# Recurrent state storage in the attention scan: scan output, in-place product, chunk carry, and the depths of the vg, uu and zz rings

A Trainium2 kernel in raw Bass, reviewed for correctness before it was run.

## The reference

~~~python
import numpy as np
import jax
import jax.numpy as jnp
def _softmax(x, axis=-1):
    return jax.nn.softmax(x, axis=axis)
def _gelu(x):
    return jax.nn.gelu(x, approximate=True)
def _silu(x):
    return jax.nn.silu(x)
def _sigmoid(x):
    return jax.nn.sigmoid(x)
def _layernorm(x, axis=-1, eps=1e-05):
    m = jnp.mean(x, axis=axis, keepdims=True)
    v = jnp.var(x, axis=axis, keepdims=True)
    return (x - m) / jnp.sqrt(v + eps)
def _scatter_add(tgt, idx, src, axis=0):
    return tgt.at[idx].add(src)
def _segment_sum(src, seg, n):
    return jax.ops.segment_sum(src, seg, n)
kernel_name = 'mk_lm_tower_d1_tok_ids1024_r4_026ec1'
def setup_inputs(seed: int=0):
    np.random.seed(seed)
    _w = jnp.asarray
    def _rec_inputs():
        import jax
        import jax.numpy as jnp
        _rk = jax.random.key(seed)
        x = jax.random.randint(jax.random.fold_in(_rk, 1), (2, 1024), 0, 12564, jnp.int32)
        return x
    x = _rec_inputs()
    def _L0_tok_setup():
        import jax, jax.numpy as jnp
        import numpy as np
        VOCAB, DIM, N_DOM, EXP = (50257, 256, 8, 32)
        B, S = (4, 1024)
        key = jax.random.key(seed)
        k1, k2, k3, k4, k5, k6 = jax.random.split(key, 6)
        token_ids = jax.random.randint(k1, (B, S), 0, VOCAB, dtype=jnp.int32)
        dom = jax.random.randint(k2, (VOCAB,), 0, N_DOM, dtype=jnp.int32)
        routed = jax.random.uniform(k3, (VOCAB,)) < 0.2
        domain_map = jnp.where(routed, dom, jnp.int32(-1))
        emb_table = jax.random.normal(k4, (VOCAB, DIM), dtype=jnp.float32) * 0.02
        lim_e = 0.1 * np.sqrt(6.0 / (DIM + EXP))
        lim_p = 0.1 * np.sqrt(6.0 / (EXP + DIM))
        W_exp = jax.random.uniform(k5, (N_DOM, EXP, DIM), minval=-lim_e, maxval=lim_e, dtype=jnp.float32)
        W_proj = jax.random.uniform(k6, (N_DOM, DIM, EXP), minval=-lim_p, maxval=lim_p, dtype=jnp.float32)
        return {'token_ids': token_ids, 'domain_map': domain_map, 'emb_table': emb_table, 'W_exp': W_exp, 'W_proj': W_proj}
    _L0_tok_all = _L0_tok_setup()
    _L0_tok_in = {k: v for k, v in _L0_tok_all.items() if k in ('domain_map', 'emb_table', 'W_exp', 'W_proj')}
    del _L0_tok_all
    def _L0_attn_setup():
        import jax, jax.numpy as jnp
        import numpy as np
        import math
        B, L, D, H = (4, 1024, 256, 16)
        d = D // H
        def _stp_forward(x, Wqkv_w, Wqkv_b, out_w, out_b, W_static, Lambda_raw, Gamma):
            b, l, dm = x.shape
            scale = 1.0 / math.sqrt(d)
            qkv = x @ Wqkv_w.T + Wqkv_b
            qkv = qkv.reshape(b, l, 3, H, d)
            qkv = jnp.transpose(qkv, (2, 0, 3, 1, 4))
            q, k, v = (qkv[0], qkv[1], qkv[2])
            k = k * scale
            retention = 1.0 - jax.nn.sigmoid(Lambda_raw)
            qs = jnp.moveaxis(q, 2, 0)
            ks_ = jnp.moveaxis(k, 2, 0)
            vs = jnp.moveaxis(v, 2, 0)
            def step(state, qkv_t):
                q_t, k_t, v_t = qkv_t
                hebbian = jnp.einsum('bhi,bhj->bhij', v_t, k_t)
                state = retention[None] * state + Gamma[None] * hebbian
                y_t = jnp.einsum('bhij,bhj->bhi', W_static[None] + state, q_t)
                return (state, y_t)
            state0 = jnp.zeros((b, H, d, d), dtype=x.dtype)
            _, ys = jax.lax.scan(step, state0, (qs, ks_, vs))
            y = jnp.transpose(ys, (1, 0, 2, 3)).reshape(b, l, dm)
            return y @ out_w.T + out_b
        key = jax.random.key(seed)
        ks = jax.random.split(key, 8)
        s = 0.02
        x = jax.random.normal(ks[0], (B, L, D), dtype=jnp.float32)
        Wqkv_w = jax.random.normal(ks[1], (3 * D, D), dtype=jnp.float32) * s
        Wqkv_b = jnp.zeros((3 * D,), dtype=jnp.float32)
        out_w = jax.random.normal(ks[2], (D, D), dtype=jnp.float32) * s
        out_b = jnp.zeros((D,), dtype=jnp.float32)
        W_static = jax.random.normal(ks[3], (H, d, d), dtype=jnp.float32) * s
        Lambda_raw = jax.random.uniform(ks[4], (H, d, d), dtype=jnp.float32, minval=-3.0, maxval=3.0)
        g = 0.5 / math.sqrt(d)
        Gamma = jax.random.uniform(ks[5], (H, d, d), dtype=jnp.float32, minval=-g, maxval=g)
        return {'x': x, 'Wqkv_w': Wqkv_w, 'Wqkv_b': Wqkv_b, 'out_w': out_w, 'out_b': out_b, 'W_static': W_static, 'Lambda_raw': Lambda_raw, 'Gamma': Gamma}
    _L0_attn_all = _L0_attn_setup()
    _L0_attn_in = {k: v for k, v in _L0_attn_all.items() if k in ('Wqkv_w', 'Wqkv_b', 'out_w', 'out_b', 'W_static', 'Lambda_raw', 'Gamma')}
    del _L0_attn_all
    def _L0_ffn_setup():
        import jax, jax.numpy as jnp
        import numpy as np
        QMAX = 127.0
        EPS = 1e-08
        def _quantize_per_token(x):
            amax = jnp.clip(jnp.max(jnp.abs(x), axis=-1, keepdims=True), EPS, None)
            scale = amax / QMAX
            x_q = jnp.clip(jnp.round(x / scale), -128, 127)
            return (x_q, scale)
        def _quantize_per_channel(w):
            amax = jnp.clip(jnp.max(jnp.abs(w), axis=-1, keepdims=True), EPS, None)
            scale = amax / QMAX
            w_q = jnp.clip(jnp.round(w / scale), -128, 127)
            return (w_q, scale)
        key = jax.random.key(seed)
        k1, k2, k3 = jax.random.split(key, 3)
        B, S, DIN, DOUT = (8, 1024, 256, 256)
        x = jax.random.normal(k1, (B, S, DIN), dtype=jnp.float32)
        weight = jax.random.normal(k2, (DOUT, DIN), dtype=jnp.float32) * 0.02
        bias = jax.random.normal(k3, (DOUT,), dtype=jnp.float32)
        return {'x': x, 'weight': weight, 'bias': bias}
    _L0_ffn_all = _L0_ffn_setup()
    _L0_ffn_in = {k: v for k, v in _L0_ffn_all.items() if k in ('weight', 'bias')}
    del _L0_ffn_all
    return {'x': x, 'L0_tok_domain_map': _L0_tok_in['domain_map'], 'L0_tok_emb_table': _L0_tok_in['emb_table'], 'L0_tok_W_exp': _L0_tok_in['W_exp'], 'L0_tok_W_proj': _L0_tok_in['W_proj'], 'L0_attn_Wqkv_w': _L0_attn_in['Wqkv_w'], 'L0_attn_Wqkv_b': _L0_attn_in['Wqkv_b'], 'L0_attn_out_w': _L0_attn_in['out_w'], 'L0_attn_out_b': _L0_attn_in['out_b'], 'L0_attn_W_static': _L0_attn_in['W_static'], 'L0_attn_Lambda_raw': _L0_attn_in['Lambda_raw'], 'L0_attn_Gamma': _L0_attn_in['Gamma'], 'L0_ffn_weight': _L0_ffn_in['weight'], 'L0_ffn_bias': _L0_ffn_in['bias']}
def reference(x, L0_tok_domain_map, L0_tok_emb_table, L0_tok_W_exp, L0_tok_W_proj, L0_attn_Wqkv_w, L0_attn_Wqkv_b, L0_attn_out_w, L0_attn_out_b, L0_attn_W_static, L0_attn_Lambda_raw, L0_attn_Gamma, L0_ffn_weight, L0_ffn_bias):
    import jax
    import jax.numpy as jnp
    def _L0_tok_ref(token_ids, domain_map, emb_table, W_exp, W_proj):
        import jax, jax.numpy as jnp
        import numpy as np
        VOCAB, DIM, N_DOM, EXP = (50257, 256, 8, 32)
        B, S = (4, 1024)
        base = emb_table[token_ids]
        dom = domain_map[token_ids]
        out = base
        n_domains = W_exp.shape[0]
        for d in range(n_domains):
            mask = (dom == d)[..., None].astype(base.dtype)
            expanded = jnp.einsum('bsd,ed->bse', base, W_exp[d])
            corr = jnp.einsum('bse,de->bsd', expanded, W_proj[d])
            out = out + 0.1 * corr * mask
        return out
    def _L0_attn_ref(x, Wqkv_w, Wqkv_b, out_w, out_b, W_static, Lambda_raw, Gamma):
        import jax, jax.numpy as jnp
        import numpy as np
        import math
        B, L, D, H = (4, 1024, 256, 16)
        d = D // H
        def _stp_forward(x, Wqkv_w, Wqkv_b, out_w, out_b, W_static, Lambda_raw, Gamma):
            b, l, dm = x.shape
            scale = 1.0 / math.sqrt(d)
            qkv = x @ Wqkv_w.T + Wqkv_b
            qkv = qkv.reshape(b, l, 3, H, d)
            qkv = jnp.transpose(qkv, (2, 0, 3, 1, 4))
            q, k, v = (qkv[0], qkv[1], qkv[2])
            k = k * scale
            retention = 1.0 - jax.nn.sigmoid(Lambda_raw)
            qs = jnp.moveaxis(q, 2, 0)
            ks_ = jnp.moveaxis(k, 2, 0)
            vs = jnp.moveaxis(v, 2, 0)
            def step(state, qkv_t):
                q_t, k_t, v_t = qkv_t
                hebbian = jnp.einsum('bhi,bhj->bhij', v_t, k_t)
                state = retention[None] * state + Gamma[None] * hebbian
                y_t = jnp.einsum('bhij,bhj->bhi', W_static[None] + state, q_t)
                return (state, y_t)
            state0 = jnp.zeros((b, H, d, d), dtype=x.dtype)
            _, ys = jax.lax.scan(step, state0, (qs, ks_, vs))
            y = jnp.transpose(ys, (1, 0, 2, 3)).reshape(b, l, dm)
            return y @ out_w.T + out_b
        return _stp_forward(x, Wqkv_w, Wqkv_b, out_w, out_b, W_static, Lambda_raw, Gamma)
    def _L0_ffn_ref(x, weight, bias):
        import jax, jax.numpy as jnp
        import numpy as np
        QMAX = 127.0
        EPS = 1e-08
        def _quantize_per_token(x):
            amax = jnp.clip(jnp.max(jnp.abs(x), axis=-1, keepdims=True), EPS, None)
            scale = amax / QMAX
            x_q = jnp.clip(jnp.round(x / scale), -128, 127)
            return (x_q, scale)
        def _quantize_per_channel(w):
            amax = jnp.clip(jnp.max(jnp.abs(w), axis=-1, keepdims=True), EPS, None)
            scale = amax / QMAX
            w_q = jnp.clip(jnp.round(w / scale), -128, 127)
            return (w_q, scale)
        B, S, DIN = x.shape
        w_q, w_scale = _quantize_per_channel(weight.astype(jnp.float32))
        x_flat = x.reshape(-1, DIN).astype(jnp.float32)
        x_q, x_scale = _quantize_per_token(x_flat)
        out = jnp.matmul(x_q, w_q.T) * x_scale * w_scale.T
        out = out.reshape(B, S, -1) + bias
        return out.astype(x.dtype)
    h = _L0_tok_ref(x, L0_tok_domain_map, L0_tok_emb_table, L0_tok_W_exp, L0_tok_W_proj)
    h = h + _L0_attn_ref(_layernorm(h, axis=-1), L0_attn_Wqkv_w, L0_attn_Wqkv_b, L0_attn_out_w, L0_attn_out_b, L0_attn_W_static, L0_attn_Lambda_raw, L0_attn_Gamma)
    h = h + _L0_ffn_ref(_layernorm(h, axis=-1), L0_ffn_weight, L0_ffn_bias)
    return h
_drawn_inputs = setup_inputs
def setup_inputs(seed=0):
    import zlib
    import numpy as np
    out = dict(_drawn_inputs(seed))
    spreads = {'L0_attn_Wqkv_b': (0.0, 0.8), 'L0_attn_out_b': (0.0, 2.0)}
    factors = {'L0_tok_W_exp': 56.125,
     'L0_tok_W_proj': 57.013,
     'L0_attn_Lambda_raw': 8.0,
     'L0_attn_Gamma': 8.0,
     'L0_attn_W_static': 64.0,
     'L0_ffn_weight': 5.826}
    for name, (base, spread) in spreads.items():
        noise = np.random.default_rng([zlib.crc32(name.encode()), seed]).standard_normal(out[name].shape)
        drawn = base * np.exp(spread * noise) if base else spread * noise
        out[name] = jnp.asarray(drawn.astype(out[name].dtype))
    for name, factor in factors.items():
        out[name] = (out[name] * factor).astype(out[name].dtype)
    return out
~~~

## The kernel before

This version passed the check below.

~~~python
from contextlib import ExitStack
import numpy as np
import concourse.bass as bass
from concourse import mybir
from concourse.alu_op_type import AluOpType as ALU
F32 = mybir.dt.float32
BF16 = mybir.dt.bfloat16
I32 = mybir.dt.int32
ACT = mybir.ActivationFunctionType
AX = mybir.AxisListType
P = 128
BATCH, SEQ, DIM, HEADS, HD = 2, 1024, 256, 16, 16
TOKENS = BATCH * SEQ
NTILE = TOKENS // P
T = 512
TT = T // P
NC = TOKENS // T
KD = DIM // P
HG = HEADS * HD // P
UNITS = HG * HD
NB = 4
NA = HD // NB
PARTS = 3
NDOM, EXP = 8, 32
ROUND = 12582912.0
QMAX, QEPS, LNEPS = 127.0, 1e-8, 1e-5
LAG = 8
LEAD = 4
NVR, NVG, NU, NZ = 2, 4, 4, 8
FRONT, BACK, OWN = 1, -1, 0
PE_PLAN = [(0, OWN, "q", 1), (5, BACK, "attn", 0), (5.5, BACK, "attn", 1), (7, FRONT, "base_t", 0),
           (7.5, FRONT, "base_t", 1), (8.5, FRONT, "expand", 0), (9.2, FRONT, "expand", 1), (10, BACK, "xq_t", 0),
           (10.5, BACK, "xq_t", 1), (12, BACK, "ffn", 0), (12.5, BACK, "ffn", 1), (13, FRONT, "masked_t", 0),
           (13.5, FRONT, "masked_t", 1), (14.5, FRONT, "corr", 0), (15.2, FRONT, "corr", 1), (18, FRONT, "xhat_t", 0),
           (18.5, FRONT, "xhat_t", 1), (19.5, FRONT, "v", 0), (20.1, FRONT, "v", 1), (21, FRONT, "v_less", 0), (21.2, FRONT, "v_less", 1), (22, FRONT, "v_less2", 0),
           (22.2, FRONT, "v_less2", 1), (22.5, FRONT, "k", 0), (23.5, FRONT, "k", 1), (24.5, FRONT, "q", 0)]
ACT_PLAN = [(1, OWN, "q", 1), (4, BACK, "y", 1), (5.5, BACK, "attn", 0), (6, BACK, "attn", 1), (6.4, BACK, "sqrt2", 0), (6.8, BACK, "sqrt2", 1), (7.3, BACK, "xhat2", 0), (7.7, BACK, "xhat2", 1),
            (7.5, FRONT, "base_t", 0), (8, FRONT, "base_t", 1), (9, BACK, "quant", 0), (9.4, BACK, "quant", 1), (10.5, BACK, "xq_t", 0),
            (11, BACK, "xq_t", 1), (13.8, FRONT, "masked_t", 0), (14.2, FRONT, "masked_t", 1),
            (15, FRONT, "corr", 0), (15.6, FRONT, "corr", 1), (16.4, FRONT, "sqrt1", 0), (16.8, FRONT, "sqrt1", 1), (17.3, FRONT, "xhat", 0), (17.7, FRONT, "xhat", 1), (18.5, FRONT, "xhat_t", 0),
            (19, FRONT, "xhat_t", 1), (20, OWN, "y", 0), (20.4, FRONT, "v_hi", 0), (21, FRONT, "v_hi", 1),
            (21.5, FRONT, "v_mid", 0), (22, FRONT, "v_mid", 1), (22.5, FRONT, "v_lo", 0), (23, FRONT, "v_lo", 1), (23.2, FRONT, "k", 0), (24.4, FRONT, "k", 1),
            (25.5, FRONT, "q", 0)]
DVE_PLAN = [(6, BACK, "stat2", 0), (6.3, BACK, "stat2", 1), (7, BACK, "rstd2", 0), (7.4, BACK, "rstd2", 1), (8, BACK, "amax", 0), (8.4, BACK, "amax", 1),
            (9.3, FRONT, "mask", 0), (9.8, FRONT, "mask", 1), (13, BACK, "out", 0), (13.4, BACK, "out", 1),
            (15.2, FRONT, "stat1", 0), (16, FRONT, "stat1", 1), (17, FRONT, "rstd1", 0), (17.4, FRONT, "rstd1", 1)]
POOL_PLAN = [(-30, FRONT, "gather", 0), (-29, FRONT, "gather", 1), (-28, FRONT, "gather", 2), (-27, FRONT, "gather", 3), (-25, FRONT, "domain", 0), (-24, FRONT, "domain", 1), (-23, FRONT, "domain", 2), (-22, FRONT, "domain", 3), (9, BACK, "bias", 0)]
PE_SETUP = [(5, "w_t", 0), (5.5, "w_t", 1)]
ACT_SETUP = [(10, "bo_hi", 0), (12, "bo_mid", 0), (14, "bo_lo", 0), (4, "w_round", 0), (6, "w_hi", 0), (9, "w_mid", 0)]
DVE_SETUP = [(11, "bo_less", 0), (13, "bo_less2", 0), (3, "w_amax", 0), (5, "w_deq", 0), (7, "w_res", 0), (10, "w_lo", 0)]
def calendar(plan, setup, lead):
    at = {}
    for phase in range(-1, NC + 1):
        for tau, kind, name, half in plan:
            c = phase + kind
            if 0 <= c < NC:
                when = tau + phase * UNITS + lead
                at.setdefault(int(when // 1), []).append((when, name, c, half))
    for tau, name, half in setup:
        at.setdefault(int(tau + lead), []).append((tau + lead, name, 0, half))
    return {slot: [entry[1:] for entry in sorted(todo)] for slot, todo in at.items()}
def tower_kernel(nc, ids, domain_map, table, w_exp, w_proj, w_q, w_k, w_v, b_q, b_k, b_v, w_o, b_o,
                 static, lam, gam, w_f, b_f, dom_of_col, ident, first_rows, sel_v, sel_y, out):
    pe_at = calendar(PE_PLAN, PE_SETUP, LEAD)
    act_at = calendar(ACT_PLAN, ACT_SETUP, LEAD)
    dve_at = calendar(DVE_PLAN, DVE_SETUP, 0)
    pool_at = calendar(POOL_PLAN, [], 0)
    SLOTS = range(-3 * UNITS, (NC + 1) * UNITS)
    uses = [key for slot in SLOTS for key in pe_at.get(slot, []) if not key[0].startswith("v_less")]
    use = {key: (n % 2, n // 2) for n, key in enumerate(uses)}
    def unit(g):
        c, n = divmod(g, UNITS)
        hg, m = divmod(n, HD)
        return c, n, hg, m % NA, m // NA
    with ExitStack() as ctx:
        def sb(name, shape, dt=F32):
            return ctx.enter_context(nc.sbuf_tensor(name, shape, dt))
        def ps(name, shape, dt=F32):
            return ctx.enter_context(nc.psum_tensor(name, shape, dt))
        def sem(name):
            return ctx.enter_context(nc.semaphore(name))
        ids_sb = sb("ids_sb", [P, NTILE], I32)
        wexp = sb("wexp", [P, KD, NDOM * EXP])
        wproj = sb("wproj", [P, KD, DIM])
        wq = sb("wq", [P, KD, DIM])
        wk = sb("wk", [P, KD, DIM])
        wv = sb("wv", [P, KD, DIM])
        wo = sb("wo", [P, HG, DIM])
        wf = sb("wf", [P, KD, DIM])
        wf_parts = sb("wf_parts", [P, PARTS, KD, DIM], BF16)
        bq = sb("bq", [P, HG])
        bk = sb("bk", [P, HG])
        bk4 = sb("bk4", [P, HG])
        bv = sb("bv", [P, HG])
        bo = sb("bo", [P, DIM])
        bf = sb("bf", [P, DIM])
        wst = sb("wst", [P, HG, P])
        lam_sb = sb("lam_sb", [P, UNITS])
        gam_sb = sb("gam_sb", [P, UNITS])
        domcol = sb("domcol", [P, NDOM * EXP])
        idf = sb("idf", [P, P])
        idb = sb("idb", [P, P], BF16)
        rows32 = sb("rows32", [PARTS * 32, P])
        rows = sb("rows", [PARTS * 32, P], BF16)
        bo_part = sb("bo_part", [P, PARTS - 1, DIM], BF16)
        bo_rows = sb("bo_rows", [PARTS * 32, DIM], BF16)
        neg_idb = sb("neg_idb", [P, P], BF16)
        selv32 = sb("selv32", [P, NB, P])
        selv = sb("selv", [P, NB, P], BF16)
        sely = sb("sely", [P, NB, 32])
        rnd = sb("rnd", [P, 1])
        rnd_neg = sb("rnd_neg", [P, 1])
        dom_i = sb("dom_i", [P, NTILE], I32)
        dom_f = sb("dom_f", [P, NTILE])
        tok = sb("tok", [P, NTILE, DIM])
        emb_t = sb("emb_t", [P, KD, T])
        act_t = sb("act_t", [P, KD, T])
        masked = sb("masked", [P, TT, DIM])
        tmp_f = sb("tmp_f", [P, TT, DIM])
        tmp_b = sb("tmp_b", [P, TT, DIM])
        xq = sb("xq", [P, TT, DIM], BF16)
        xq_t = sb("xq_t", [P, KD, T], BF16)
        kk = sb("kk", [P, 2, HG, T])
        q_sb = sb("q_sb", [P, HG, T])
        v_part = [sb(f"v_part{p}", [P, HG, T], BF16) for p in range(PARTS)]
        v_rows = sb("v_rows", [PARTS * 32, 2, HG, NA, T], BF16)
        y_t = sb("y_t", [P, HG, T])
        vg = sb("vg", [P, NVG, T])
        uu = sb("uu", [P, NU, T])
        state = sb("state", [P, UNITS, T])
        zz = sb("zz", [P, NZ, T])
        bn = sb("bn", [P, 2, TT, 6])
        mv = sb("mv", [P, 2, TT, 2])
        ve = sb("ve", [P, 2, TT])
        sd = sb("sd", [P, 2, TT])
        nr = sb("nr", [P, 2, 4, TT])
        rstd = sb("rstd", [P, 2, TT])
        nmr = sb("nmr", [P, 2, TT])
        am = sb("am", [P, TT])
        xs = sb("xs", [P, TT])
        xinv = sb("xinv", [P, TT])
        wam = sb("wam", [P, KD])
        ws = sb("ws", [P, KD])
        winv = sb("winv", [P, KD])
        vr_ps = ps("vr_ps", [P, NVR, T])
        q_ps = ps("q_ps", [P, HG, T])
        y_ps = ps("y_ps", [P, T])
        scr = ps("scr", [P, 2, T])
        r_ps = ps("r_ps", [P, T])
        scr_two = [scr[:, i, :].rearrange("p (b d) -> p b d", b=2) for i in range(2)]
        scr_bf = [scr[:, i, 0:T // 2].bitcast(BF16).rearrange("p (k t) -> p k t", k=KD) for i in range(2)]
        s_ids = sem("s_ids")
        s_w_tok, s_w_tok2, s_w_qkv, s_w_unit, s_w_back = (sem(n) for n in ("s_w_tok", "s_w_tok2", "s_w_qkv", "s_w_unit", "s_w_back"))
        s_base = [[sem(f"s_base{c}_{h}") for h in range(2)] for c in range(NC)]
        s_dom = [sem(f"s_dom{c}") for c in range(NC)]
        s_const = sem("s_const")
        s_cast = sem("s_cast")
        s_sig = sem("s_sig")
        s_ret = sem("s_ret")
        s_full = [sem("s_full0"), sem("s_full1")]
        s_free = [sem("s_free0"), sem("s_free1")]
        s_var = [sem("s_var1"), sem("s_var2")]
        s_sqrt = [sem("s_sqrt1"), sem("s_sqrt2")]
        s_rstd = [sem("s_rstd1"), sem("s_rstd2")]
        s_xhat = [sem("s_xhat1"), sem("s_xhat2")]
        s_vleft = [sem("s_vleft0"), sem("s_vleft1")]
        s_vpart = [sem("s_vhi"), sem("s_vmid")]
        s_vrows = [sem(f"s_vrows{p}") for p in range(PARTS)]
        s_amax = sem("s_amax")
        s_round = sem("s_round")
        s_xq = sem("s_xq")
        s_h2b = sem("s_h2b")
        s_stored = sem("s_stored")
        s_vr = sem("s_vr")
        s_vg = sem("s_vg")
        s_u = sem("s_u")
        s_scan = sem("s_scan")
        s_z = sem("s_z")
        s_y = sem("s_y")
        s_yt = sem("s_yt")
        s_bo = sem("s_bo")
        s_wq = sem("s_wq")
        s_dve = sem("s_dve")
        def filled(eng, name, c, h):
            bank, before = use[name, c, h]
            eng.wait_ge(s_full[bank], before + 1)
            return bank
        def taken(eng, name, c, h):
            bank, before = use[name, c, h]
            eng.wait_ge(s_free[bank], before + 1)
        block = ctx.enter_context(nc.Block())
        @block.sync
        def _(sp):
            sp.dma_start(ids_sb[:], ids).then_inc(s_ids, 16)
            for dst, src in ((idf, ident), (wexp, w_exp), (domcol, dom_of_col)):
                sp.dma_start(dst[:], src).then_inc(s_w_tok, 16)
            sp.dma_start(wproj[:], w_proj).then_inc(s_w_tok2, 16)
            for dst, src in ((wv, w_v), (bv, b_v), (wk, w_k), (bk, b_k), (wq, w_q), (bq, b_q)):
                sp.dma_start(dst[:], src).then_inc(s_w_qkv, 16)
            for dst, src in ((lam_sb, lam), (gam_sb, gam), (wst, static), (selv32, sel_v), (sely, sel_y)):
                sp.dma_start(dst[:], src).then_inc(s_w_unit, 16)
            for dst, src in ((wf, w_f), (wo, w_o), (bo, b_o), (rows32, first_rows), (bf, b_f)):
                sp.dma_start(dst[:], src).then_inc(s_w_back, 16)
            out_v = out.rearrange("b (c t p) d -> (b c) p t d", c=2 * SEQ // T, p=P)
            def move_v(c):
                if c >= 2:
                    sp.wait_ge(s_vr, UNITS * (c - 1))
                for p in range(PARTS):
                    if p < PARTS - 1:
                        sp.wait_ge(s_vpart[p], HG * (c + 1))
                    else:
                        taken(sp, "v", c, 0)
                        taken(sp, "v", c, 1)
                    for a in range(NA):
                        sp.dma_start(v_rows[32 * p:32 * p + 32, c % 2, :, a, :],
                                     v_part[p][32 * a:32 * a + 32, :, :]).then_inc(s_vrows[p], 16)
            def store(c):
                for h in range(2):
                    taken(sp, "ffn", c, h)
                    sp.dma_start(out_v[2 * c + h], tok[:, TT * c + 2 * h:TT * c + 2 * h + 2, :]).then_inc(s_stored, 16)
            move_v(0)
            for c in range(1, NC):
                if c >= 2:
                    store(c - 2)
                move_v(c)
            store(NC - 2)
            store(NC - 1)
            sp.wait_ge(s_stored, 16 * 2 * NC)
        @block.gpsimd
        def _(pool):
            pool.wait_ge(s_ids, 16)
            def gather(c, t):
                ix = bass.IndirectOffsetOnAxis(ap=ids_sb[:, TT * c + t:TT * c + t + 1], axis=0)
                pool.indirect_dma_start(tok[:, TT * c + t, :], None, table, ix).then_inc(s_base[c][t // 2], 16)
            def domain(c, t):
                ix = bass.IndirectOffsetOnAxis(ap=ids_sb[:, TT * c + t:TT * c + t + 1], axis=0)
                pool.indirect_dma_start(dom_i[:, TT * c + t:TT * c + t + 1], None, domain_map, ix)\
                    .then_inc(s_dom[c], 16)
            def bias(c, _):
                pool.wait_ge(s_xhat[1], 2 * c + 2)
                if c == 0:
                    pool.wait_ge(s_w_back, 80)
                h = tok[:, TT * c:TT * c + TT, :]
                pool.tensor_tensor(h, h, bf[:].rearrange("p (o d) -> p o d", o=1).to_broadcast([P, TT, DIM]),
                                   ALU.add).then_inc(s_h2b, 1)
            stage = {"gather": gather, "domain": domain, "bias": bias}
            for slot in SLOTS:
                if 0 <= slot < NC * UNITS:
                    c, n, hg, a, b = unit(slot)
                    if n == 0:
                        taken(pool, "k", c, 0)
                        taken(pool, "k", c, 1)
                    pool.wait_ge(s_vg, slot + 1)
                    if slot >= NU:
                        pool.wait_ge(s_scan, slot - NU + 1)
                    pool.tensor_tensor(uu[:, slot % NU, :], vg[:, slot % NVG, :], kk[:, c % 2, hg, :],
                                       ALU.mult).then_inc(s_u, 1)
                for name, c, h in pool_at.get(slot, []):
                    stage[name](c, h)
        @block.scalar
        def _(act):
            act.wait_ge(s_w_tok, 48)
            act.activation(idb[:], idf[:], ACT.Copy).then_inc(s_cast, 1)
            act.wait_ge(s_w_unit, 80)
            act.activation(lam_sb[:], lam_sb[:], ACT.Sigmoid).then_inc(s_sig, 1)
            act.activation(selv[:], selv32[:], ACT.Copy)
            act.activation(neg_idb[:], idf[:], ACT.Copy, scale=-1.0).then_inc(s_cast, 1)
            act.wait_ge(s_w_tok2, 16)
            act.activation(wproj[:], wproj[:], ACT.Copy, scale=0.1).then_inc(s_cast, 1)
            act.wait_ge(s_w_qkv, 96)
            act.activation(bk4[:], bk[:], ACT.Copy, scale=0.25).then_inc(s_cast, 1)
            act.wait_ge(s_cast, 4)
            def evacuate(name, dst, reader):
                def step(c, h):
                    bank = filled(act, name, c, h)
                    if c >= 1 and reader:
                        filled(act, reader[0], c - 1, h if reader[1] is None else reader[1])
                    act.activation(dst[:, :, T // 2 * h:T // 2 * (h + 1)], scr_two[bank], ACT.Copy)\
                       .then_inc(s_free[bank], 1)
                return step
            def residual(name):
                def step(c, h):
                    bank = filled(act, name, c, h)
                    act.activation(tok[:, TT * c + 2 * h:TT * c + 2 * h + 2, :], scr_two[bank], ACT.Copy)\
                       .then_inc(s_free[bank], 1)
                return step
            def q(c, hg):
                bank = filled(act, "q", c, hg)
                if c >= 1:
                    act.wait_ge(s_y, (UNITS * (c - 1) + HD * (hg + 1)) // NA)
                act.activation(q_sb[:, hg, :], scr[:, bank, :], ACT.Identity, bias=bq[:, hg:hg + 1])
                act.activation(q_ps[:, hg, :], scr[:, bank, :], ACT.Identity, bias=bq[:, hg:hg + 1])\
                   .then_inc(s_free[bank], 1)
            def v_part_of(p):
                def step(c, hg):
                    bank = filled(act, "v", c, hg)
                    if p:
                        act.wait_ge(s_vleft[p - 1], HG * c + hg + 1)
                    if c >= 1 and hg == 0:
                        act.wait_ge(s_vrows[p], 16 * NA * c)
                        if c == 1:
                            act.wait_ge(s_vr, HD)
                    act.activation(v_part[p][:, hg, :], scr[:, bank, :], ACT.Identity, bias=bv[:, hg:hg + 1])\
                       .then_inc(s_free[bank] if p == PARTS - 1 else s_vpart[p], 1)
                return step
            def k(c, hg):
                bank = filled(act, "k", c, hg)
                if c >= 2:
                    act.wait_ge(s_u, UNITS * (c - 1))
                act.activation(kk[:, c % 2, hg, :], scr[:, bank, :], ACT.Identity, bias=bk4[:, hg:hg + 1],
                               scale=HD ** -0.5).then_inc(s_free[bank], 1)
            def y(c, hg):
                act.wait_ge(s_y, (UNITS * c + HD * (hg + 1)) // NA)
                if c >= 1:
                    filled(act, "attn", c - 1, 1)
                act.activation(y_t[:, hg, :], y_ps[:], ACT.Copy).then_inc(s_yt, 1)
            def sqrt(n):
                def step(c, h):
                    act.wait_ge(s_var[n], 2 * c + h + 1)
                    two = slice(2 * h, 2 * h + 2)
                    act.activation(sd[:, n, two], ve[:, n, two], ACT.Sqrt).then_inc(s_sqrt[n], 1)
                return step
            def xhat(n, dst):
                def step(c, h):
                    if n == 0 and c >= 1:
                        filled(act, "xhat_t", c - 1, h)
                    act.wait_ge(s_rstd[n], 2 * c + h + 1)
                    for t in (2 * h, 2 * h + 1):
                        last = act.activation(dst[:, t, :], tok[:, TT * c + t, :], ACT.Identity,
                                              bias=nmr[:, n, t:t + 1], scale=rstd[:, n, t:t + 1])
                    last.then_inc(s_xhat[n], 1)
                return step
            def quant(c, h):
                act.wait_ge(s_amax, 2 * c + h + 1)
                for t in (2 * h, 2 * h + 1):
                    last = act.activation(tmp_b[:, t, :], tmp_b[:, t, :], ACT.Identity, bias=rnd[:],
                                          scale=xinv[:, t:t + 1])
                last.then_inc(s_round, 1)
                act.wait_ge(s_round, 2 * c + h + 1)
                if c >= 1:
                    filled(act, "xq_t", c - 1, h)
                two = slice(2 * h, 2 * h + 2)
                act.activation(xq[:, two, :], tmp_b[:, two, :], ACT.Identity, bias=rnd_neg[:]).then_inc(s_xq, 1)
            def xq_evac(c, h):
                bank = filled(act, "xq_t", c, h)
                if c >= 1:
                    filled(act, "ffn", c - 1, h)
                act.activation(xq_t[:, :, T // 2 * h:T // 2 * (h + 1)], scr_bf[bank], ACT.Copy)\
                   .then_inc(s_free[bank], 1)
            def bo_hi(*_):
                act.wait_ge(s_w_back, 80)
                act.activation(rows[:], rows32[:], ACT.Copy)
                act.activation(bo_part[:, 0, :], bo[:], ACT.Copy).then_inc(s_bo, 1)
            def bo_mid(*_):
                act.wait_ge(s_bo, 2)
                act.activation(bo_rows[0:32, :], bo_part[0:32, 0, :], ACT.Copy)
                act.activation(bo_rows[32:64, :], bo[32:64, :], ACT.Copy)
                act.activation(bo_part[:, 1, :], bo[:], ACT.Copy).then_inc(s_bo, 1)
            def bo_lo(*_):
                act.wait_ge(s_bo, 4)
                act.activation(bo_rows[64:96, :], bo[64:96, :], ACT.Copy).then_inc(s_bo, 1)
            def w_round(*_):
                act.wait_ge(s_wq, 1)
                for k_ in range(KD):
                    last = act.activation(wf[:, k_, :], wf[:, k_, :], ACT.Identity, bias=rnd[:],
                                          scale=winv[:, k_:k_ + 1])
                last.then_inc(s_wq, 1)
            def w_hi(*_):
                for k_ in range(KD):
                    bank = filled(act, "w_t", 0, k_)
                    last = act.activation(wf_parts[:, 0, k_, :], scr[:, bank, 0:DIM], ACT.Copy)
                last.then_inc(s_wq, 1)
            def w_mid(*_):
                taken(act, "w_t", 0, 0)
                taken(act, "w_t", 0, 1)
                act.activation(wf_parts[:, 1], wf[:], ACT.Copy).then_inc(s_wq, 1)
            stage = {"base_t": evacuate("base_t", emb_t, ("corr", None)), "masked_t": evacuate("masked_t", emb_t, None),
                     "xhat_t": evacuate("xhat_t", act_t, ("q", 1)),
                     "corr": residual("corr"), "attn": residual("attn"),
                     "q": q, "v_hi": v_part_of(0), "v_mid": v_part_of(1), "v_lo": v_part_of(2), "k": k, "y": y, "sqrt1": sqrt(0),
                     "sqrt2": sqrt(1), "xhat": xhat(0, tmp_f), "xhat2": xhat(1, tmp_b), "quant": quant,
                     "xq_t": xq_evac, "w_round": w_round, "bo_hi": bo_hi, "bo_mid": bo_mid, "bo_lo": bo_lo, "w_hi": w_hi, "w_mid": w_mid}
            for slot in SLOTS:
                if 0 <= slot < NC * UNITS:
                    act.wait_ge(s_vr, slot + 1)
                    if slot >= NVG:
                        act.wait_ge(s_u, slot - NVG + 1)
                    n = slot % UNITS
                    act.activation(vg[:, slot % NVG, :], vr_ps[:, slot % NVR, :], ACT.Copy,
                                   scale=gam_sb[:, n:n + 1]).then_inc(s_vg, 1)
                for name, c, h in act_at.get(slot, []):
                    stage[name](c, h)
        @block.vector
        def _(dve):
            chain = [0]
            def link(ins):
                chain[0] += 1
                ins.then_inc(s_dve, 1)
                dve.wait_ge(s_dve, chain[0])
            dve.memset(rnd[:], ROUND)
            dve.memset(rnd_neg[:], -ROUND).then_inc(s_const, 1)
            dve.wait_ge(s_sig, 1)
            dve.tensor_scalar(r_ps[:, 0:UNITS], lam_sb[:], -1.0, 1.0, ALU.mult, ALU.add).then_inc(s_ret, 1)
            def mask(c, h):
                if h == 0:
                    dve.wait_ge(s_dom[c], 16 * TT)
                    link(dve.tensor_copy(dom_f[:, TT * c:TT * c + TT], dom_i[:, TT * c:TT * c + TT]))
                bank = filled(dve, "expand", c, h)
                if c >= 1:
                    filled(dve, "masked_t", c - 1, h)
                for i in range(2):
                    t = 2 * h + i
                    last = dve.scalar_tensor_tensor(masked[:, t, :], domcol[:], dom_f[:, TT * c + t:TT * c + t + 1],
                                                    scr_two[bank][:, i, :], ALU.is_equal, ALU.mult)
                last.then_inc(s_free[bank], 1)
            def stats(n, name):
                def step(c, h):
                    taken(dve, name, c, h)
                    for t in (2 * h, 2 * h + 1):
                        last = dve.bn_stats(bn[:, n, t, :], tok[:, TT * c + t, :])
                    link(last)
                    for t in (2 * h, 2 * h + 1):
                        last = dve.bn_aggr(mv[:, n, t, :], bn[:, n, t, :])
                    link(last)
                    two = slice(2 * h, 2 * h + 2)
                    dve.tensor_scalar(ve[:, n, two], mv[:, n, two, 1], LNEPS, None, ALU.add).then_inc(s_var[n], 1)
                return step
            def rsqrt(n):
                def step(c, h):
                    dve.wait_ge(s_sqrt[n], 2 * c + h + 1)
                    two = slice(2 * h, 2 * h + 2)
                    r0, sq, vs, fix = (nr[:, n, i, two] for i in range(4))
                    link(dve.reciprocal(r0, sd[:, n, two]))
                    link(dve.tensor_tensor(sq, r0, r0, ALU.mult))
                    link(dve.tensor_tensor(vs, sq, ve[:, n, two], ALU.mult))
                    link(dve.tensor_scalar(fix, vs, -0.5, 1.5, ALU.mult, ALU.add))
                    link(dve.tensor_tensor(rstd[:, n, two], r0, fix, ALU.mult))
                    dve.scalar_tensor_tensor(nmr[:, n, two], mv[:, n, two, 0], -1.0, rstd[:, n, two], ALU.mult,
                                             ALU.mult).then_inc(s_rstd[n], 1)
                return step
            def amax(c, h):
                dve.wait_ge(s_xhat[1], 2 * c + h + 1)
                two = slice(2 * h, 2 * h + 2)
                link(dve.tensor_reduce(am[:, two], tmp_b[:, two, :], AX.X, ALU.max, apply_absolute_value=True))
                link(dve.tensor_scalar(xs[:, two], am[:, two], QEPS, 1.0 / QMAX, ALU.max, ALU.mult))
                dve.reciprocal(xinv[:, two], xs[:, two]).then_inc(s_amax, 1)
            def finish(c, h):
                bank = filled(dve, "ffn", c, h)
                if h == 0:
                    dve.wait_ge(s_h2b, c + 1)
                for i in range(2):
                    t = 2 * h + i
                    x = tok[:, TT * c + t, :]
                    last = dve.scalar_tensor_tensor(x, scr_two[bank][:, i, :], xs[:, t:t + 1], x, ALU.mult, ALU.add)
                last.then_inc(s_free[bank], 1)
            def bo_less(*_):
                dve.wait_ge(s_bo, 1)
                dve.tensor_tensor(bo[:], bo[:], bo_part[:, 0, :], ALU.subtract).then_inc(s_bo, 1)
            def bo_less2(*_):
                dve.wait_ge(s_bo, 3)
                dve.tensor_tensor(bo[:], bo[:], bo_part[:, 1, :], ALU.subtract).then_inc(s_bo, 1)
            def w_amax(*_):
                dve.wait_ge(s_w_back, 80)
                link(dve.tensor_reduce(wam[:], wf[:], AX.X, ALU.max, apply_absolute_value=True))
                link(dve.tensor_scalar(ws[:], wam[:], QEPS, 1.0 / QMAX, ALU.max, ALU.mult))
                dve.reciprocal(winv[:], ws[:]).then_inc(s_wq, 1)
            def w_deq(*_):
                dve.wait_ge(s_wq, 2)
                for k_ in range(KD):
                    last = dve.tensor_scalar(wf[:, k_, :], wf[:, k_, :], -ROUND, ws[:, k_:k_ + 1], ALU.add, ALU.mult)
                last.then_inc(s_wq, 1)
            def w_res(*_):
                dve.wait_ge(s_wq, 4)
                for k_ in range(KD):
                    bank = filled(dve, "w_t", 0, k_)
                    dve.tensor_tensor(wf[:, k_, :], scr[:, bank, 0:DIM], wf_parts[:, 0, k_, :], ALU.subtract)\
                       .then_inc(s_free[bank], 1)
            def w_lo(*_):
                dve.wait_ge(s_wq, 5)
                dve.tensor_tensor(wf_parts[:, 2], wf[:], wf_parts[:, 1], ALU.subtract).then_inc(s_wq, 1)
            def scan(g):
                c, n, hg, a, b = unit(g)
                dve.wait_ge(s_u, g + 1)
                start = 0.0 if c % (SEQ // T) == 0 else state[:, n, T - 1:T]
                dve.tensor_tensor_scan(state[:, n, :], r_ps[:, n:n + 1].to_broadcast([P, T]), uu[:, g % NU, :],
                                       start, ALU.mult, ALU.add).then_inc(s_scan, 1)
            def product(g):
                c, n, hg, a, b = unit(g)
                if n % HD == 0:
                    taken(dve, "q", c, hg)
                dve.wait_ge(s_scan, g + 2)
                if g >= NZ:
                    dve.wait_ge(s_y, (g + 1 - NZ) // NA + 1)
                q = q_ps[:, hg, :].rearrange("p (o t) -> p o t", o=1).to_broadcast([P, 2, T])
                dve.tensor_tensor(zz[:, g % NZ:g % NZ + 2, :], state[:, n:n + 2, :], q, ALU.mult).then_inc(s_z, 1)
            stage = {"mask": mask, "stat1": stats(0, "corr"), "rstd1": rsqrt(0), "stat2": stats(1, "attn"),
                     "rstd2": rsqrt(1), "amax": amax, "out": finish, "w_amax": w_amax, "bo_less": bo_less, "bo_less2": bo_less2, "w_deq": w_deq,
                     "w_res": w_res, "w_lo": w_lo}
            dve.wait_ge(s_w_tok, 48)
            for slot in SLOTS:
                if 0 <= slot < NC * UNITS:
                    if slot == 0:
                        dve.wait_ge(s_ret, 1)
                    scan(slot)
                if 2 < slot <= NC * UNITS + 1 and slot % 2:
                    product(slot - 3)
                for name, c, h in dve_at.get(slot, []):
                    stage[name](c, h)
        @block.tensor
        def _(pe):
            def scratch(name, c, h):
                bank, before = use[name, c, h]
                if before:
                    pe.wait_ge(s_free[bank], before)
                return bank
            def transposes(name, src, wait, ident_, view):
                def step(c, h):
                    bank = scratch(name, c, h)
                    wait(c, h)
                    for i in range(2):
                        for k_ in range(KD):
                            last = pe.transpose(view[bank][:, k_, P * i:P * i + P],
                                                src(c, 2 * h + i)[:, P * k_:P * k_ + P], ident_[:])
                    last.then_inc(s_full[bank], 1)
                return step
            def token_major(name, weight):
                def step(c, h):
                    bank = scratch(name, c, h)
                    if (name, c, h) == ("corr", 0, 0):
                        pe.wait_ge(s_cast, 3)
                    for i in range(2):
                        t = 2 * h + i
                        for k_ in range(KD):
                            last = pe.matmul(scr_two[bank][:, i, :], emb_t[:, k_, P * t:P * t + P], weight[:, k_, :],
                                             start=(k_ == 0), stop=(k_ == KD - 1 and name == "expand"))
                        if name == "corr":
                            last = pe.matmul(scr_two[bank][:, i, :], idf[:], tok[:, TT * c + t, :], start=False, stop=True)
                    last.then_inc(s_full[bank], 1)
                return step
            def channel_major(name, weight):
                def step(c, hg):
                    bank = scratch(name, c, hg)
                    if c == 0:
                        pe.wait_ge(s_w_qkv, 96)
                    for k_ in range(KD):
                        last = pe.matmul(scr[:, bank, :], weight[:, k_, P * hg:P * hg + P], act_t[:, k_, :],
                                         start=(k_ == 0), stop=(k_ == KD - 1))
                    last.then_inc(s_full[bank], 1)
                return step
            def v(c, hg):
                bank = scratch("v", c, hg)
                if c == 0:
                    pe.wait_ge(s_w_qkv, 96)
                for k_ in range(KD):
                    last = pe.matmul(scr[:, bank, :], wv[:, k_, P * hg:P * hg + P], act_t[:, k_, :],
                                     start=(k_ == 0), stop=(k_ == KD - 1))
                last.then_inc(s_full[bank], 1)
            def v_less(p):
                def step(c, hg):
                    bank, _ = use["v", c, hg]
                    pe.wait_ge(s_vpart[p], HG * c + hg + 1)
                    pe.matmul(scr[:, bank, :], neg_idb[:], v_part[p][:, hg, :], start=False, stop=True,
                              skip_group_check=True).then_inc(s_vleft[p], 1)
                return step
            def attn(c, h):
                bank = scratch("attn", c, h)
                pe.wait_ge(s_yt, HG * (c + 1))
                if c == 0:
                    pe.wait_ge(s_w_back, 80)
                    pe.wait_ge(s_bo, 5)
                for i in range(2):
                    t = 2 * h + i
                    x = scr_two[bank][:, i, :]
                    pe.matmul(x, rows[:], bo_rows[:], start=True, stop=False)
                    pe.matmul(x, idf[:], tok[:, TT * c + t, :], start=False, stop=False)
                    for hg in range(HG):
                        last = pe.matmul(x, y_t[:, hg, P * t:P * t + P], wo[:, hg, :],
                                         start=False, stop=(hg == HG - 1))
                last.then_inc(s_full[bank], 1)
            def ffn(c, h):
                bank = scratch("ffn", c, h)
                if c == 0:
                    pe.wait_ge(s_wq, 6)
                taken(pe, "xq_t", c, h)
                for i in range(2):
                    t = 2 * h + i
                    for n in range(PARTS * KD):
                        p, k_ = n // KD, n % KD
                        last = pe.matmul(scr_two[bank][:, i, :], xq_t[:, k_, P * t:P * t + P], wf_parts[:, p, k_, :],
                                         start=(n == 0), stop=(n == PARTS * KD - 1))
                last.then_inc(s_full[bank], 1)
            def w_t(_, k_):
                bank = scratch("w_t", 0, k_)
                pe.wait_ge(s_wq, 3)
                for o in range(KD):
                    last = pe.transpose(scr[:, bank, P * o:P * o + P], wf[:, o, P * k_:P * k_ + P], idf[:])
                last.then_inc(s_full[bank], 1)
            stage = {"base_t": transposes("base_t", lambda c, t: tok[:, TT * c + t, :],
                                          lambda c, h: pe.wait_ge(s_base[c][h], 16 * 2), idf, scr_two),
                     "expand": token_major("expand", wexp),
                     "masked_t": transposes("masked_t", lambda c, t: masked[:, t, :],
                                            lambda c, h: taken(pe, "expand", c, h), idf, scr_two),
                     "corr": token_major("corr", wproj),
                     "xhat_t": transposes("xhat_t", lambda c, t: tmp_f[:, t, :],
                                          lambda c, h: pe.wait_ge(s_xhat[0], 2 * c + h + 1), idf, scr_two),
                     "v": v, "v_less": v_less(0), "v_less2": v_less(1), "k": channel_major("k", wk), "q": channel_major("q", wq),
                     "xq_t": transposes("xq_t", lambda c, t: xq[:, t, :], lambda c, h: pe.wait_ge(s_xq, 2 * c + h + 1),
                                        idb, scr_bf),
                     "attn": attn, "ffn": ffn, "w_t": w_t}
            operand = {"expand": "base_t", "corr": "masked_t", "v": "xhat_t", "k": "xhat_t", "q": "xhat_t"}
            def spread(g):
                c, n, hg, a, b = unit(g)
                if n % HD == 0 and g > 0:
                    for p in range(PARTS):
                        pe.wait_ge(s_vrows[p], 16 * NA * (c + 1))
                if g >= NVR:
                    pe.wait_ge(s_vg, g - NVR + 1)
                if g < HD:
                    if g == 0:
                        taken(pe, "v", 0, 0)
                    rows_a = slice(32 * a, 32 * a + 32)
                    for p in range(PARTS):
                        last = pe.matmul(vr_ps[:, g % NVR, :], selv[rows_a, b, :], v_part[p][rows_a, 0, :],
                                         start=(p == 0), stop=(p == PARTS - 1))
                    last.then_inc(s_vr, 1)
                    return
                pe.matmul(vr_ps[:, g % NVR, :], selv[0:PARTS * 32, b, :], v_rows[:, c % 2, hg, a, :], start=True, stop=True)\
                  .then_inc(s_vr, 1)
            def collect(g):
                c, n, hg, a, b = unit(g)
                if n % HD == 0 and g > 0:
                    pe.wait_ge(s_yt, g // HD)
                if b == 0:
                    taken(pe, "q", c, hg)
                    pe.matmul(y_ps[:], wst[:, hg, :], q_sb[:, hg, :], start=True, stop=True)
                pe.wait_ge(s_z, (g + NA) // 2)
                for a in range(NA):
                    last = pe.matmul(y_ps[32 * a:32 * a + 32, :], sely[:, b, :], zz[:, (g + a) % NZ, :],
                                     start=False, stop=True, skip_group_check=True)
                last.then_inc(s_y, 1)
            pe.wait_ge(s_w_tok, 48)
            for slot in SLOTS:
                if slot == 0:
                    pe.wait_ge(s_cast, 4)
                if 0 <= slot < NC * UNITS:
                    spread(slot)
                g = slot - LAG - NA + 1
                if g >= 0 and g % NA == 0 and g < NC * UNITS:
                    collect(g)
                for name, c, h in pe_at.get(slot, []):
                    if name in ("v", "k", "q"):
                        taken(pe, operand[name], c, 0)
                        taken(pe, operand[name], c, 1)
                    elif name in operand:
                        taken(pe, operand[name], c, h)
                    stage[name](c, h)
def kernel(**inputs):
    import concourse.bacc as _bacc
    from concourse.bass_utils import run_bass_kernel_spmd as _run
    def halves(m):
        return m.reshape(KD, P, -1).transpose(1, 0, 2)
    g = {k: np.asarray(v) for k, v in inputs.items()}
    rows = np.arange(DIM).reshape(HG, P // HD, NA, NB).transpose(0, 2, 1, 3).reshape(-1)
    w_qkv, b_qkv = g["L0_attn_Wqkv_w"], g["L0_attn_Wqkv_b"]
    def per_unit(m):
        m = m.reshape(HG, P // HD, NA, NB, HD).transpose(1, 4, 0, 3, 2)
        return m.reshape(P, UNITS)
    h8 = np.arange(P) // HD
    sel_v = np.zeros((NA, P // HD, NB, NB, P), np.float32)
    sel_y = np.zeros((P, NB, P // HD, NB), np.float32)
    for b in range(NB):
        for h in range(P // HD):
            sel_v[:, h, b, b, h8 == h] = 1.0
            sel_y[h8 == h, b, h, b] = 1.0
    first_rows = np.zeros((PARTS * 32, P), np.float32)
    first_rows[::32] = 1.0
    static = np.zeros((P // HD, HD, HG, NA, P // HD, NB), np.float32)
    w = g["L0_attn_W_static"].reshape(HG, P // HD, NA, NB, HD)
    for h in range(P // HD):
        static[h, :, :, :, h, :] = w[:, h].transpose(3, 0, 1, 2)
    static = static.reshape(P, HG, P)
    arrays = {
        "ids": g["x"].reshape(NTILE, P).T,
        "domain_map": g["L0_tok_domain_map"].reshape(-1, 1),
        "table": g["L0_tok_emb_table"],
        "w_exp": halves(g["L0_tok_W_exp"].reshape(NDOM * EXP, DIM).T),
        "w_proj": halves(g["L0_tok_W_proj"].transpose(0, 2, 1).reshape(NDOM * EXP, DIM)),
        "w_q": halves(w_qkv[:DIM].T),
        "w_k": halves(w_qkv[DIM:2 * DIM].T),
        "w_v": halves(w_qkv[2 * DIM:][rows].T),
        "b_q": b_qkv[:DIM].reshape(HG, P).T,
        "b_k": b_qkv[DIM:2 * DIM].reshape(HG, P).T,
        "b_v": b_qkv[2 * DIM:][rows].reshape(HG, P).T,
        "w_o": halves(g["L0_attn_out_w"].T[rows]),
        "b_o": np.broadcast_to(g["L0_attn_out_b"], (P, DIM)),
        "static": static,
        "lam": per_unit(g["L0_attn_Lambda_raw"]),
        "gam": per_unit(g["L0_attn_Gamma"]),
        "w_f": halves(g["L0_ffn_weight"]),
        "b_f": np.broadcast_to(g["L0_ffn_bias"], (P, DIM)),
        "dom_of_col": np.broadcast_to(np.arange(NDOM * EXP, dtype=np.float32) // EXP, (P, NDOM * EXP)),
        "ident": np.eye(P, dtype=np.float32),
        "first_rows": first_rows,
        "sel_v": sel_v.reshape(P, NB, P),
        "sel_y": sel_y.reshape(P, NB, 32),
    }
    nc = _bacc.Bacc("TRN2", target_bir_lowering=False, num_devices=1)
    args = {}
    for name, a in arrays.items():
        arrays[name] = a = np.ascontiguousarray(a)
        args[name] = nc.dram_tensor(f"in_{name}", a.shape, mybir.dt.from_np(a.dtype), kind="ExternalInput").ap()
    out = nc.dram_tensor("out_h", (BATCH, SEQ, DIM), F32, kind="ExternalOutput").ap()
    tower_kernel(nc, out=out, **args)
    r = _run(nc, [{f"in_{name}": a for name, a in arrays.items()}], core_ids=[0])
    return r.results[0]["out_h"]
~~~

## The change

The full-size `state` buffer of 32 units by 512 steps is dropped. Each scan now writes its states straight into a slot of the `zz` ring, and the product with q is done in place there. Only the last column of each unit is kept, in a small `carry` tensor, so that the second chunk of a sequence can start from it. The freed SBUF pays for deeper rings (`vg` and `uu` at 8 slots, `zz` at 16), so that the engines can run further apart.

~~~diff
--- before.py
+++ after.py
@@ -25,9 +25,9 @@
 ROUND = 12582912.0
 QMAX, QEPS, LNEPS = 127.0, 1e-8, 1e-5
 LAG = 8
 LEAD = 4
-NVR, NVG, NU, NZ = 2, 4, 4, 8
+NVR, NVG, NU, NZ = 2, 8, 8, 16
 FRONT, BACK, OWN = 1, -1, 0
 PE_PLAN = [(0, OWN, "q", 1), (5, BACK, "attn", 0), (5.5, BACK, "attn", 1), (7, FRONT, "base_t", 0),
            (7.5, FRONT, "base_t", 1), (8.5, FRONT, "expand", 0), (9.2, FRONT, "expand", 1), (10, BACK, "xq_t", 0),
            (10.5, BACK, "xq_t", 1), (12, BACK, "ffn", 0), (12.5, BACK, "ffn", 1), (13, FRONT, "masked_t", 0),
@@ -126,9 +126,9 @@
         v_rows = sb("v_rows", [PARTS * 32, 2, HG, NA, T], BF16)
         y_t = sb("y_t", [P, HG, T])
         vg = sb("vg", [P, NVG, T])
         uu = sb("uu", [P, NU, T])
-        state = sb("state", [P, UNITS, T])
+        carry = sb("carry", [P, UNITS])
         zz = sb("zz", [P, NZ, T])
         bn = sb("bn", [P, 2, TT, 6])
         mv = sb("mv", [P, 2, TT, 2])
         ve = sb("ve", [P, 2, TT])
@@ -480,20 +480,23 @@
                 dve.tensor_tensor(wf_parts[:, 2], wf[:], wf_parts[:, 1], ALU.subtract).then_inc(s_wq, 1)
             def scan(g):
                 c, n, hg, a, b = unit(g)
                 dve.wait_ge(s_u, g + 1)
-                start = 0.0 if c % (SEQ // T) == 0 else state[:, n, T - 1:T]
-                dve.tensor_tensor_scan(state[:, n, :], r_ps[:, n:n + 1].to_broadcast([P, T]), uu[:, g % NU, :],
+                if g >= NZ:
+                    dve.wait_ge(s_y, (g - NZ) // NA + 1)
+                start = 0.0 if c % (SEQ // T) == 0 else carry[:, n:n + 1]
+                dve.tensor_tensor_scan(zz[:, g % NZ, :], r_ps[:, n:n + 1].to_broadcast([P, T]), uu[:, g % NU, :],
                                        start, ALU.mult, ALU.add).then_inc(s_scan, 1)
             def product(g):
                 c, n, hg, a, b = unit(g)
                 if n % HD == 0:
                     taken(dve, "q", c, hg)
                 dve.wait_ge(s_scan, g + 2)
-                if g >= NZ:
-                    dve.wait_ge(s_y, (g + 1 - NZ) // NA + 1)
+                x = zz[:, g % NZ:g % NZ + 2, :]
+                if (c + 1) % (SEQ // T):
+                    dve.tensor_copy(carry[:, n:n + 2], x[:, :, T - 1])
                 q = q_ps[:, hg, :].rearrange("p (o t) -> p o t", o=1).to_broadcast([P, 2, T])
-                dve.tensor_tensor(zz[:, g % NZ:g % NZ + 2, :], state[:, n:n + 2, :], q, ALU.mult).then_inc(s_z, 1)
+                dve.tensor_tensor(x, x, q, ALU.mult).then_inc(s_z, 1)
             stage = {"mask": mask, "stat1": stats(0, "corr"), "rstd1": rsqrt(0), "stat2": stats(1, "attn"),
                      "rstd2": rsqrt(1), "amax": amax, "out": finish, "w_amax": w_amax, "bo_less": bo_less, "bo_less2": bo_less2, "w_deq": w_deq,
                      "w_res": w_res, "w_lo": w_lo}
             dve.wait_ge(s_w_tok, 48)
~~~

## The check

The check is the build for the chip, then a run in the instruction-level simulator with its race detector on. The run must end, and the outputs must be finite and agree with the reference within bounds. The ways it can end:

A. it passes
B. a data race: two accesses to the same memory (SBUF, PSUM or DRAM) that nothing orders, a PSUM bank conflict among them
C. a semaphore race: a wait that different increments can meet, or an increment or clear that is not ordered with a wait and can change what the wait sees
D. deadlock or hang: instructions wait on each other for ever, whether the build finds the cycle, the simulator stops, or the run times out
E. NaN or inf turns up in an output or on the way
F. wrong values: finite, but they differ from the reference by more than the check allows
G. a read of memory that was never written or still holds another tile's data, or an access out of bounds
H. the build refuses the kernel: no space, an operand or instruction that the hardware rules do not allow, or a check of the builder such as low-precision accumulation
I. the chip stops the program with an error

## The review, before the run

Constants: UNITS = 32, HD = 16, NA = 4, T = 512, NC = 4, two chunks per sequence.

**zz ring, the most changed buffer.** The scan writes slot `g % 16`, the product rewrites it, and PE reads it in `collect`. The previous tenant is unit g-16, in collect group (g-16)//4. `collect` increments `s_y` once per group of four, on its last matmul. `dve.wait_ge(s_y, (g - NZ) // NA + 1)` is therefore exactly the end of that group: g=16 waits for 1, g=19 for 1, g=20 for 2. The product needs no wait of its own, because its two slots have belonged to it since the scans. g is even and NZ is even, so `g % NZ:g % NZ + 2` never wraps.

**Scan to product, same engine.** `dve.wait_ge(s_scan, g + 2)` covers both scans before the copy and the multiply read them.

**Product to PE.** `pe.wait_ge(s_z, (g + NA) // 2)`: for g=0 this is 2, the products of units 0 and 2, which cover slots 0 to 3. Right.

**carry.** It is written when `(c + 1) % 2` is nonzero, so c = 0 and 2. It is read when c is 1 or 3. The copy stands before the in-place multiply, so it takes the state and not state times q.
- The copy has no increment of its own, but the multiply behind it increments `s_z`. PE waits for that and then raises `s_y`. Scan g+32 waits for the group of g+16, which is later than that of g, so the read after write is ordered. The old code already lets a later DVE increment cover an earlier instruction, as with the memset of `rnd`.
- Chunk 2 rewrites a column that chunk 1's scan read. DVE has waited on `s_scan` past that scan.
- Every column is written before its first read.

**Copy, then multiply.** `dve.tensor_copy(carry[:, n:n + 2], x[:, :, T - 1])` reads bytes that the next DVE instruction overwrites, with no semaphore between. This is write after read on one in-order engine. The stale case measured in the Trainium skill (VectorE page) is read after write, which is a different hazard. A detector that demands a semaphore for every same-engine conflict would object here. This place deserves the least trust.

**vg and uu at 8.** Both guards are written with the constants: `s_u >= slot - NVG + 1` on ACT and `s_scan >= slot - NU + 1` on Pool. No other line assumes a depth of 4. `kk`, `v_rows`, `q_ps` and `y_t` have their own waits on `s_u`, `s_vr`, `s_y` and `filled`.

**Lost ordering.** DVE may now run further ahead of PE. `q_ps` is rewritten only after `s_y` for that half, which follows its products. `ve`, `rstd`, `xinv` and `masked` are held by `s_sqrt`, ACT program order, `s_xhat` and `filled`, so none needs the removed wait.

**Deadlock.** Scan g needs a collect at PE slot g-5 or earlier. Before the change, the products issued ahead of the same scan already needed later groups: at slot 16, product 12 wanted `s_y` of 2, and the scan now wants 1. The new waits are weaker, so no cycle can be new. `collect` at multiples of 16 still waits for `s_yt`, whose ACT step waits for earlier collects and, from chunk 1 on, for the `attn` of the chunk before.

**Space and operands.** `state` frees 64 KiB per partition; the rings add 8 + 8 + 16 KiB and `carry` 128 bytes. The [P,2] strided copy, the [P,1] fp32 initial value and the exact in-place fp32 `tensor_tensor` are ordinary forms; `finish` already works in place. All operands start at partition 0. PSUM is unchanged at 8 banks.

**Numerics.** The same fp32 operations run on the same values, and the copy is fp32 to fp32. Sequences restart at c = 0 and 2 with 0.0.

Chances: A 80%, B 11%, C 1%, D 2%, E 0.5%, F 3%, G 1%, H 1%, I 0.5%.

Forecast: A.

## The result

The version failed with a data race.

~~~text
RaceCondition: Single-core race (core 0)
WRITE(zz) without proper synchronization with prior op READ(zz) which is DVE instruction #35, but this WRITE is only synchronized with DVE instructions through #32.
Prior Instruction I-1517 : DVE TensorCopy wait:S[s_scan]>=2 out=[dt.float32@carry_set:[[32, 128], [1, 2]]] in=[dt.float32@zz_set+511:[[8192, 128], [512, 2]]] 
Current Instruction I-1518 : DVE TensorTensor out=[dt.float32@zz_set:[[8192, 128], [1, 1024]]] in=[dt.float32@zz_set:[[8192, 128], [1, 1024]], dt.float32@q_ps_set:[[1024, 128], [0, 2], [1, 512]]] op=AluOpType.mult  update:S[s_z]++1
~~~

## The repair

A later version passed the same check. Against the failing version:

~~~diff
--- before.py
+++ after.py
@@ -175,6 +175,7 @@
         s_vg = sem("s_vg")
         s_u = sem("s_u")
         s_scan = sem("s_scan")
+        s_carry = sem("s_carry")
         s_z = sem("s_z")
         s_y = sem("s_y")
         s_yt = sem("s_yt")
@@ -393,6 +394,7 @@
         @block.vector
         def _(dve):
             chain = [0]
+            saved = {}
             def link(ins):
                 chain[0] += 1
                 ins.then_inc(s_dve, 1)
@@ -486,6 +488,12 @@
                 start = 0.0 if c % (SEQ // T) == 0 else carry[:, n:n + 1]
                 dve.tensor_tensor_scan(zz[:, g % NZ, :], r_ps[:, n:n + 1].to_broadcast([P, T]), uu[:, g % NU, :],
                                        start, ALU.mult, ALU.add).then_inc(s_scan, 1)
+            def keep(g):
+                c, n, hg, a, b = unit(g)
+                if (c + 1) % (SEQ // T):
+                    saved[g] = len(saved) + 1
+                    dve.wait_ge(s_scan, g + 2)
+                    dve.tensor_copy(carry[:, n:n + 2], zz[:, g % NZ:g % NZ + 2, T - 1]).then_inc(s_carry, 1)
             def product(g):
                 c, n, hg, a, b = unit(g)
                 if n % HD == 0:
@@ -493,7 +501,7 @@
                 dve.wait_ge(s_scan, g + 2)
                 x = zz[:, g % NZ:g % NZ + 2, :]
                 if (c + 1) % (SEQ // T):
-                    dve.tensor_copy(carry[:, n:n + 2], x[:, :, T - 1])
+                    dve.wait_ge(s_carry, saved[g])
                 q = q_ps[:, hg, :].rearrange("p (o t) -> p o t", o=1).to_broadcast([P, 2, T])
                 dve.tensor_tensor(x, x, q, ALU.mult).then_inc(s_z, 1)
             stage = {"mask": mask, "stat1": stats(0, "corr"), "rstd1": rsqrt(0), "stat2": stats(1, "attn"),
@@ -501,6 +509,8 @@
                      "w_res": w_res, "w_lo": w_lo}
             dve.wait_ge(s_w_tok, 48)
             for slot in SLOTS:
+                if 2 < slot <= NC * UNITS + 1 and slot % 2:
+                    keep(slot - 3)
                 if 0 <= slot < NC * UNITS:
                     if slot == 0:
                         dve.wait_ge(s_ret, 1)
~~~

## Which parts matter

Each of these was run through the same check:

- only the part of the repair at lines 178 to 178 (from `s_z = sem("s_z")`) of the failing version: failed with a data race, as before
- only the part of the repair at lines 396 to 396 (from `def link(ins):`) of the failing version: failed with a data race, as before
- the repair without its part at lines 496 to 496 (from `dve.tensor_copy(carry[:, n:n + 2], x[:, :, T - 1])`) of the failing version: failed with a data race ("RaceCondition: Single-core race (core 0) / WRITE(carry) without proper synchronization with prior op WRITE(carry) which is DVE instruction #34, but this WRITE is only synchronized with DVE instructions through #32. / Prior Instruction I-1514 : DVE TensorCopy wait:S[s_scan]>=2 out=[dt.float32@carry_set:[[32, 128], [1, 2]]] in=[dt.float32@zz_set+511:[[8192, 128], [512, 2]]]  update:S[s_carry]++1")

## Why

**The fault.** Two consecutive Vector instructions of `product` touch the same bytes of `zz`:

- `dve.tensor_copy(carry[:, n:n + 2], x[:, :, T - 1])` reads the last column of two slots.
- `dve.tensor_tensor(x, x, q, ALU.mult).then_inc(s_z, 1)` then overwrites those two slots.

The copy increments no semaphore, and no instruction or wait stands between the two (the line `q = ...` only builds a view). The last wait ahead of them is `dve.wait_ge(s_scan, g + 2)`, which knows about scans; no wait issued before the copy can cover the copy. The detector wants an ordering for a write after a read even when one engine issues both.

**The numbers.** The copy's `wait:S[s_scan]>=2` means g = 0, and its offsets (column 0 of `carry`, element 511 of `zz`) agree. Vector instructions ahead of slot 0 can be counted from the code:

- 3 at the start: two memsets and the `r_ps` step.
- 5 for `mask` of chunk 0 (3, then 2).
- 10 for `stat1` (5 per half).
- 12 for `rstd1` (6 per half).

That makes 30. `product(0)` runs in slot 3, after `scan(3)`, so scans 0 to 3 are #31 to #34 and the copy is #35. A wait for `s_scan` of 2 covers `scan(1)`, which is #32. This is the message: the read is #35 and the write is synchronized "through #32".

It is the first product of the kernel. Every pair of chunks 0 and 2 has the same shape; chunks 1 and 3 skip the copy.

**What removes it.** Two lines make the order:

- The copy in `keep` carries `.then_inc(s_carry, 1)`.
- `product` now has `dve.wait_ge(s_carry, saved[g])` in place of its own copy. `saved[g]` is the running count of copies, so the wait covers exactly the copy of that pair.

This is a real completion wait before the overwrite, so it cures the conflict and does not merely hide it. The `s_carry` declaration and `saved = {}` are only needed by those lines; each alone failed with a data race as before.

The call of `keep` before the scan of the same slot puts one scan between the copy and the wait. That placement leaves the Vector engine something to do, but it does not itself order the copy and the product.

The third partial run kept `keep` but left the old copy in `product`, without the wait. There `keep`'s copy is #34, after scans 0 to 2, and the second copy writes the same `carry` columns with only #32 covered. The run reports that write after write. It shows that the changed line is needed, but it stops before the `zz` conflict.

**Smallest alternative, not run:** keep the copy where it was and wrap it in the existing helper, `link(dve.tensor_copy(carry[:, n:n + 2], x[:, :, T - 1]))`. It increments `s_dve` and waits for it at once.

**Not settled.** No run separates moving the copy from adding the semaphore. The failing run stopped at the first conflict, so it does not show whether the later read of `carry` by the next chunk's scan would have been accepted without the copy's own increment.

## On a chip

Harm looks unlikely, but nothing shown measures this hazard: the Trainium skill's VectorE page reports stale data for an unsynchronised same-engine read after write, and gives no measurement of a write after a read. By the code, the copy reads two elements per partition, and the multiply reaches column 511 only after 511 others, so the copy would have to lag far behind for a product to land in `carry`.

## The review in hindsight

The review found the exact pair of lines, called it the place that "deserves the least trust", and then forecast A with 11% on B. The step that went wrong is "This is write after read on one in-order engine. The stale case measured in the Trainium skill (VectorE page) is read after write, which is a different hazard." That argues about the chip, while the check is a race detector. Whether the detector accepts issue order alone was left as a conditional ("A detector that demands a semaphore for every same-engine conflict would object here") and then priced as unlikely.

The code gave no ground for that. The passing version puts `link` around the dependent back-to-back Vector steps of `stats`, `rsqrt` and `amax`, and the review pointed to no unsynchronised pair of adjacent instructions with a write after a read that had passed. In the in-place `finish` it cited, each instruction reads and writes its own tile of `tok`, so no second instruction overwrites what an earlier one read.

Counting would have shown that issue order was all that was left: the last wait covers `scan(1)`, two more scans and the copy come after that scan, and the copy has no increment, so no wait before the multiply could cover it. The ring guards, the `s_z` count, the space and the deadlock argument were not contradicted by any run above.

## What to carry to other kernels

When a change makes an operation in place, look for every earlier reader of the old contents, including one on the same engine in the line before, and name the increment that covers that reader (its own or that of a later engine instruction) and the wait on the writer, or, on the same engine, an explicit drain between the two. In this run the race detector did not take program order on the Vector engine as an ordering for a write after a read. An instruction with no increment of its own leaves a waiter to rely on the increment of a later engine instruction, and that comes too late when the very next instruction is the conflicting one.
